# Splitting the held tables through PSUM copies, so that the low-part subtraction takes one SBUF input instead of two

A Trainium2 kernel in raw Bass, reviewed for correctness before it was run.

## The reference

~~~python
import numpy as np
import jax
import jax.numpy as jnp
def _softmax(x, axis=-1):
    return jax.nn.softmax(x, axis=axis)
def _gelu(x):
    return jax.nn.gelu(x, approximate=True)
def _silu(x):
    return jax.nn.silu(x)
def _sigmoid(x):
    return jax.nn.sigmoid(x)
def _layernorm(x, axis=-1, eps=1e-05):
    m = jnp.mean(x, axis=axis, keepdims=True)
    v = jnp.var(x, axis=axis, keepdims=True)
    return (x - m) / jnp.sqrt(v + eps)
def _scatter_add(tgt, idx, src, axis=0):
    return tgt.at[idx].add(src)
def _segment_sum(src, seg, n):
    return jax.ops.segment_sum(src, seg, n)
kernel_name = 'mk_dlrm_tower_d1_rec_r8_1a6e3d'
def setup_inputs(seed: int=0):
    np.random.seed(seed)
    _w = jnp.asarray
    def _rec_inputs():
        import jax
        import jax.numpy as jnp
        _tk = jax.random.key(seed)
        ids = jnp.stack([jax.random.randint(jax.random.fold_in(_tk, 200 + f), (2048,), 0, v, jnp.int32) for f, v in enumerate([1250, 1250, 1000, 1000, 1000, 1000, 1250, 125000, 12500, 1000, 1250, 12500, 1000, 1250, 12500, 1250, 12500, 1000, 12500, 12500, 12500, 1000, 1250, 1250, 1000, 1000])], axis=1)
        tbl_0 = 0.05 * jax.random.normal(jax.random.fold_in(_tk, 500 + 0), (1250, 128), jnp.float32)
        tbl_1 = 0.05 * jax.random.normal(jax.random.fold_in(_tk, 500 + 1), (1250, 128), jnp.float32)
        tbl_2 = 0.05 * jax.random.normal(jax.random.fold_in(_tk, 500 + 2), (1000, 128), jnp.float32)
        tbl_3 = 0.05 * jax.random.normal(jax.random.fold_in(_tk, 500 + 3), (1000, 128), jnp.float32)
        tbl_4 = 0.05 * jax.random.normal(jax.random.fold_in(_tk, 500 + 4), (1000, 128), jnp.float32)
        tbl_5 = 0.05 * jax.random.normal(jax.random.fold_in(_tk, 500 + 5), (1000, 128), jnp.float32)
        tbl_6 = 0.05 * jax.random.normal(jax.random.fold_in(_tk, 500 + 6), (1250, 128), jnp.float32)
        tbl_7 = 0.05 * jax.random.normal(jax.random.fold_in(_tk, 500 + 7), (125000, 128), jnp.float32)
        tbl_8 = 0.05 * jax.random.normal(jax.random.fold_in(_tk, 500 + 8), (12500, 128), jnp.float32)
        tbl_9 = 0.05 * jax.random.normal(jax.random.fold_in(_tk, 500 + 9), (1000, 128), jnp.float32)
        tbl_10 = 0.05 * jax.random.normal(jax.random.fold_in(_tk, 500 + 10), (1250, 128), jnp.float32)
        tbl_11 = 0.05 * jax.random.normal(jax.random.fold_in(_tk, 500 + 11), (12500, 128), jnp.float32)
        tbl_12 = 0.05 * jax.random.normal(jax.random.fold_in(_tk, 500 + 12), (1000, 128), jnp.float32)
        tbl_13 = 0.05 * jax.random.normal(jax.random.fold_in(_tk, 500 + 13), (1250, 128), jnp.float32)
        tbl_14 = 0.05 * jax.random.normal(jax.random.fold_in(_tk, 500 + 14), (12500, 128), jnp.float32)
        tbl_15 = 0.05 * jax.random.normal(jax.random.fold_in(_tk, 500 + 15), (1250, 128), jnp.float32)
        tbl_16 = 0.05 * jax.random.normal(jax.random.fold_in(_tk, 500 + 16), (12500, 128), jnp.float32)
        tbl_17 = 0.05 * jax.random.normal(jax.random.fold_in(_tk, 500 + 17), (1000, 128), jnp.float32)
        tbl_18 = 0.05 * jax.random.normal(jax.random.fold_in(_tk, 500 + 18), (12500, 128), jnp.float32)
        tbl_19 = 0.05 * jax.random.normal(jax.random.fold_in(_tk, 500 + 19), (12500, 128), jnp.float32)
        tbl_20 = 0.05 * jax.random.normal(jax.random.fold_in(_tk, 500 + 20), (12500, 128), jnp.float32)
        tbl_21 = 0.05 * jax.random.normal(jax.random.fold_in(_tk, 500 + 21), (1000, 128), jnp.float32)
        tbl_22 = 0.05 * jax.random.normal(jax.random.fold_in(_tk, 500 + 22), (1250, 128), jnp.float32)
        tbl_23 = 0.05 * jax.random.normal(jax.random.fold_in(_tk, 500 + 23), (1250, 128), jnp.float32)
        tbl_24 = 0.05 * jax.random.normal(jax.random.fold_in(_tk, 500 + 24), (1000, 128), jnp.float32)
        tbl_25 = 0.05 * jax.random.normal(jax.random.fold_in(_tk, 500 + 25), (1000, 128), jnp.float32)
        _rk = jax.random.fold_in(_tk, 7)
        r_dense_x = -0.000514642 + 1.00011 * jax.random.normal(jax.random.fold_in(_rk, 101), (2048, 128), jnp.float32)
        W_top1 = 0.0456912 * jax.random.normal(jax.random.fold_in(_tk, 801), (479, 512), jnp.float32)
        W_top2 = 0.0441942 * jax.random.normal(jax.random.fold_in(_tk, 802), (512, 256), jnp.float32)
        W_top3 = 0.0625 * jax.random.normal(jax.random.fold_in(_tk, 803), (256, 1), jnp.float32)
        b_top1 = jnp.zeros((512,), jnp.float32)
        b_top2 = jnp.zeros((256,), jnp.float32)
        return (r_dense_x, ids, tbl_0, tbl_1, tbl_2, tbl_3, tbl_4, tbl_5, tbl_6, tbl_7, tbl_8, tbl_9, tbl_10, tbl_11, tbl_12, tbl_13, tbl_14, tbl_15, tbl_16, tbl_17, tbl_18, tbl_19, tbl_20, tbl_21, tbl_22, tbl_23, tbl_24, tbl_25, W_top1, b_top1, W_top2, b_top2, W_top3)
    r_dense_x, ids, tbl_0, tbl_1, tbl_2, tbl_3, tbl_4, tbl_5, tbl_6, tbl_7, tbl_8, tbl_9, tbl_10, tbl_11, tbl_12, tbl_13, tbl_14, tbl_15, tbl_16, tbl_17, tbl_18, tbl_19, tbl_20, tbl_21, tbl_22, tbl_23, tbl_24, tbl_25, W_top1, b_top1, W_top2, b_top2, W_top3 = _rec_inputs()
    def _L0_rec_setup():
        import jax, jax.numpy as jnp
        import numpy as np
        F = 26
        D = 128
        B = 2048
        _TRIU_I, _TRIU_J = np.triu_indices(F + 1, k=1)
        _TRIU_I = jnp.asarray(_TRIU_I)
        _TRIU_J = jnp.asarray(_TRIU_J)
        key = jax.random.key(seed)
        k1, k2 = jax.random.split(key)
        sparse_x = jax.random.normal(k1, (B, F, D), dtype=jnp.float32)
        dense_x = jax.random.normal(k2, (B, D), dtype=jnp.float32)
        return {'sparse_x': sparse_x, 'dense_x': dense_x}
    _L0_rec_all = _L0_rec_setup()
    _L0_rec_in = {k: v for k, v in _L0_rec_all.items() if k in ()}
    del _L0_rec_all
    return {'r_dense_x': r_dense_x, 'ids': ids, 'tbl_0': tbl_0, 'tbl_1': tbl_1, 'tbl_2': tbl_2, 'tbl_3': tbl_3, 'tbl_4': tbl_4, 'tbl_5': tbl_5, 'tbl_6': tbl_6, 'tbl_7': tbl_7, 'tbl_8': tbl_8, 'tbl_9': tbl_9, 'tbl_10': tbl_10, 'tbl_11': tbl_11, 'tbl_12': tbl_12, 'tbl_13': tbl_13, 'tbl_14': tbl_14, 'tbl_15': tbl_15, 'tbl_16': tbl_16, 'tbl_17': tbl_17, 'tbl_18': tbl_18, 'tbl_19': tbl_19, 'tbl_20': tbl_20, 'tbl_21': tbl_21, 'tbl_22': tbl_22, 'tbl_23': tbl_23, 'tbl_24': tbl_24, 'tbl_25': tbl_25, 'W_top1': W_top1, 'b_top1': b_top1, 'W_top2': W_top2, 'b_top2': b_top2, 'W_top3': W_top3}
def reference(r_dense_x, ids, tbl_0, tbl_1, tbl_2, tbl_3, tbl_4, tbl_5, tbl_6, tbl_7, tbl_8, tbl_9, tbl_10, tbl_11, tbl_12, tbl_13, tbl_14, tbl_15, tbl_16, tbl_17, tbl_18, tbl_19, tbl_20, tbl_21, tbl_22, tbl_23, tbl_24, tbl_25, W_top1, b_top1, W_top2, b_top2, W_top3):
    import jax
    import jax.numpy as jnp
    def _L0_rec_ref(sparse_x, dense_x):
        import jax, jax.numpy as jnp
        import numpy as np
        F = 26
        D = 128
        B = 2048
        _TRIU_I, _TRIU_J = np.triu_indices(F + 1, k=1)
        _TRIU_I = jnp.asarray(_TRIU_I)
        _TRIU_J = jnp.asarray(_TRIU_J)
        combined = jnp.concatenate([sparse_x, dense_x[:, None, :]], axis=1)
        interact = jnp.einsum('bfd,bgd->bfg', combined, combined)
        return interact[:, _TRIU_I, _TRIU_J]
    e = jnp.stack([tbl_0[ids[:, 0]], tbl_1[ids[:, 1]], tbl_2[ids[:, 2]], tbl_3[ids[:, 3]], tbl_4[ids[:, 4]], tbl_5[ids[:, 5]], tbl_6[ids[:, 6]], tbl_7[ids[:, 7]], tbl_8[ids[:, 8]], tbl_9[ids[:, 9]], tbl_10[ids[:, 10]], tbl_11[ids[:, 11]], tbl_12[ids[:, 12]], tbl_13[ids[:, 13]], tbl_14[ids[:, 14]], tbl_15[ids[:, 15]], tbl_16[ids[:, 16]], tbl_17[ids[:, 17]], tbl_18[ids[:, 18]], tbl_19[ids[:, 19]], tbl_20[ids[:, 20]], tbl_21[ids[:, 21]], tbl_22[ids[:, 22]], tbl_23[ids[:, 23]], tbl_24[ids[:, 24]], tbl_25[ids[:, 25]]], axis=1)
    z = _L0_rec_ref(e, r_dense_x)
    z = z.reshape(z.shape[0], -1)
    h = jnp.concatenate([z, r_dense_x], axis=1)
    h = jnp.maximum(h @ W_top1 + b_top1, 0.0)
    h = jnp.maximum(h @ W_top2 + b_top2, 0.0)
    y = h @ W_top3
    return y
_drawn_inputs = setup_inputs
def setup_inputs(seed=0):
    import zlib
    import numpy as np
    out = dict(_drawn_inputs(seed))
    spreads = {'b_top1': (0.0, 0.1), 'b_top2': (0.0, 0.1)}
    factors = {}
    for name, (base, spread) in spreads.items():
        noise = np.random.default_rng([zlib.crc32(name.encode()), seed]).standard_normal(out[name].shape)
        drawn = base * np.exp(spread * noise) if base else spread * noise
        out[name] = jnp.asarray(drawn.astype(out[name].dtype))
    for name, factor in factors.items():
        out[name] = (out[name] * factor).astype(out[name].dtype)
    return out
~~~

## The kernel before

This version passed the check below.

~~~python
import concourse.bass as bass
from concourse import mybir
from contextlib import ExitStack
import math
def diagonals(features):
    wide = features - 1
    half = wide // 2
    short = (half - 1) // 3
    split = 2 * short + 1
    first = [1, short + 1, split + 1]
    rest = [(half + 1, 0, half), (split, 0, half), (split, half, half)]
    return [[(n * wide, first[c] + n, 0, wide) for n in range(short)] + [(short * wide, *rest[c])] for c in range(3)]
def pairs(features):
    out = []
    for chunk in diagonals(features):
        for _, d, first, rows in chunk:
            for i in range(first, first + rows):
                a, b = i, i + d
                if b >= features:
                    a, b = i + 1, b - features
                out.append((min(a, b), max(a, b)))
    return out
def dlrm_tower_kernel(nc, x_t, ids_g, ids_h, gathered, held, w1, b1, w2, b2, w3, out):
    fp32 = mybir.dt.float32
    f32r = mybir.dt.float32r
    i32 = mybir.dt.int32
    u32 = mybir.dt.uint32
    ALU = mybir.AluOpType
    ACT = mybir.ActivationFunctionType
    UC = x_t.shape[1]
    UNITS, NH = ids_h.shape[0], ids_h.shape[1] // UC
    D = gathered[0].shape[1]
    B = UNITS * UC
    NG = len(gathered)
    F = NG + 1 + NH
    DENSE = NG
    TILE = 128
    UNIT = UC // TILE
    S = 4
    SIDES = 2
    PAIR = S // SIDES
    M = PAIR * F
    SIDE = 128 // SIDES
    FR = F + 1
    ROWS_UP = SIDE * (SIDES - 1) + M + 1
    BANK = 512
    GB = 8
    BATCHES = UC // S // GB
    HALF = BATCHES // UNIT
    GROUPS = UC // S
    PAIRS = F * (F - 1) // 2
    ZC = 3
    ZR = PAIRS // ZC
    CHUNKS = diagonals(F)
    H1, H2 = w1.shape[1], w2.shape[1]
    N1, N2 = H1 // 128, H2 // 128
    HR = held.shape[0]
    HC = held.shape[1] // (NH * D)
    PIECES = 2
    PC = HC // PIECES
    SLOTS = NH
    PER_ROW = 2
    AHEAD = 2
    BANKS = [(f, min(4, NG - f)) for f in range(0, NG, 4)]
    NB = len(BANKS)
    NP = -(-NH // 2)
    RING = 3
    GRING = 2
    assert UNIT == 2 and N1 == 4 and N2 == 2 and NH % 2 == 0
    assert ZC * ZR == PAIRS and HR == 128 and PC * PIECES == HC and NH % PER_ROW == 0 and GB * M <= BANK
    def merged(*spans):
        at = [(start + (end - start) * (n + 0.5) / len(steps), m, n, step)
              for m, (steps, start, end) in enumerate(spans) for n, step in enumerate(steps)]
        return [step for *_, step in sorted(at)]
    HELD_BACK = [("l1", n) for n in range(N1)] + [("l2", n) for n in range(N2)]
    def steps(later, last=False):
        rows = [("rows", w) for w in range(UNIT * NB)]
        tables = [("held", o) for o in range(NH)]
        gram = [("gram", b) for b in range(BATCHES)]
        z = [("z", c) for c in range(ZC)] if later else []
        l1 = [("l1", n) for n in range(N1)] if later and not last else []
        l2 = [("l2", n) for n in range(N2)] + [("weigh", 0)] if later and not last else []
        l3 = [("l3", 0)] if later and not last else []
        following = [("next hot", (o, q)) for o in range(2) for q in range(PIECES)]
        found = []
        for step in merged((rows[:NB], 0.05, 0.8), (tables, 0, 1), ([("dense", 0)], 0.6, 0.8), (z, 0.58, 0.64),
                           (l1, 0.74, 1)):
            found.append(step)
            if step[0] == "held" and step[1] + 2 < NH:
                found += [("hot", (step[1] + 2, q)) for q in range(PIECES)]
        found += merged((rows[NB:], 0, 1), (gram[:HALF], 0.1, 1), (l2, 0, 0.7), (following[:PIECES], 0, 1))
        return found + [("parts", 0)] + merged((gram[HALF:], 0, 1), (l3, 0, 0.1), (following[PIECES:], 0, 1))
    def is_last(j):
        return j == UNITS - 1
    order = steps(False)
    ring = [(kind, k if kind == "rows" else k // 2) for kind, k in order
            if kind == "rows" or (kind == "held" and k % 2 == 0)]
    NE = len(ring)
    place = {bank: e for e, bank in enumerate(ring)}
    copies = [("dense", 0) if kind == "dense" else (kind, k) if kind == "rows" else (kind, k // 2) for kind, k in order
              if kind in ("rows", "dense") or (kind == "held" and k % 2 == 1)]
    def by_vector(kind, k):
        return False
    act_nth = {c: n for n, c in enumerate(c for c in copies if not by_vector(*c))}
    dve_nth = {c: n for n, c in enumerate(c for c in copies if by_vector(*c))}
    NA, NV = len(act_nth), len(dve_nth)
    def products_by_vector(b):
        return False
    GV = sum(products_by_vector(b) for b in range(BATCHES))
    GA = BATCHES - GV
    ctx = ExitStack()
    with ctx:
        placed_at = {}
        def sb(name, shape, dt):
            placed_at[name] = -(-nc.sbuf_base // 32) * 32
            return ctx.enter_context(nc.sbuf_tensor(name, shape, dt))
        def sem(name):
            return ctx.enter_context(nc.semaphore(name))
        gram = sb("gram", [ROWS_UP, PAIR, F, GROUPS], fp32)
        z_h = sb("z_h", [ZR, ZC, UC], f32r)
        z_l = sb("z_l", [ZR, ZC, UC], f32r)
        h1_h = sb("h1_h", [128, N1, UC], f32r)
        h1_x = sb("h1_x", [128, 2, UC], fp32)
        h2 = nc.alloc_sbuf_tensor_at("h2", [128, N2, UC], fp32, offset=placed_at["z_h"])
        y = nc.alloc_sbuf_tensor_at("y", [1, UC], fp32, offset=placed_at["h1_x"])
        def raw_and_low(name, shape, raw_shape=None, raw_name=None):
            low = sb(name, shape, f32r)
            return nc.alloc_sbuf_tensor_at(raw_name or name[:-1] + "raw", raw_shape or shape, fp32,
                                           offset=placed_at[name]), low
        idx = sb("idx", [128, B // TILE, NG], i32)
        emb = sb("emb", [128, UNIT, NG, D], fp32)
        z_raw, h1_l = raw_and_low("h1_l", [128, N1, UC], [ZR, ZC, UC], "z_raw")
        dense = sb("dense", [128, UC], fp32)
        ident = sb("ident", [128, 128], fp32)
        row_ids = sb("row_ids", [HR, HC], i32)
        ids_row = sb("ids_row", [128, SLOTS, UC], i32)
        hot = sb("hot", [HR, 2, HC, UC], f32r)
        late = {}
        late_at = placed_at["hot"]
        for name, shape, dt in (("z_raw", [ZR, ZC, UC], fp32), ("z_h", [ZR, ZC, UC], f32r), ("z_l", [ZR, ZC, UC], f32r),
                                ("den_h", [128, S, GROUPS], f32r), ("den_l", [128, S, GROUPS], f32r),
                                ("weigh", [128, 2, UC], fp32), ("y", [1, UC], fp32)):
            late[name] = nc.alloc_sbuf_tensor_at("late_" + name, shape, dt, offset=late_at)
            late_at += 4 * math.prod(shape[1:])
        assert late_at <= placed_at["hot"] + 4 * 2 * HC * UC
        held_h = sb("held_h", [HR, NH, HC, D], f32r)
        held_raw, held_l = raw_and_low("held_l", [HR, NH, HC, D])
        feat = sb("feat", [128, UC, F], fp32)
        feat_v = feat[:, :, :].rearrange("d b f -> d f b")
        den_h = sb("den_h", [128, S, GROUPS], f32r)
        den_l = sb("den_l", [128, S, GROUPS], f32r)
        w1z_h = sb("w1z_h", [ZR, ZC, H1], f32r)
        w1z_raw, w1z_l = raw_and_low("w1z_l", [ZR, ZC, H1])
        w1d_h = sb("w1d_h", [128, H1], f32r)
        w1d_raw, w1d_l = raw_and_low("w1d_l", [128, H1])
        w2_h = sb("w2_h", [128, N1, H2], f32r)
        w2_raw, w2_l = raw_and_low("w2_l", [128, N1, H2])
        w3_sb = sb("w3_sb", [128, N2], fp32)
        ones = sb("ones", [128, 1], fp32)
        b1_sb = sb("b1_sb", [128, N1], fp32)
        b2_sb = sb("b2_sb", [128, N2], fp32)
        weight_parts = [tuple(w[:, c, :] for w in (w1z_raw, w1z_h, w1z_l)) for c in range(ZC)]
        weight_parts += [tuple(w[:] for w in (w1d_raw, w1d_h, w1d_l))]
        weight_parts += [tuple(w[:, c:c + 2, :] for w in (w2_raw, w2_h, w2_l)) for c in range(0, N1, 2)]
        NW = len(weight_parts)
        products_dram = nc.dram_tensor("products_dram", [2, S, FR, F, GROUPS], fp32)
        def ps(name, shape):
            return ctx.enter_context(nc.psum_tensor(name, shape, fp32))
        ps_feat = ps("ps_feat", [128, RING, BANK])
        ps_gram = ps("ps_gram", [128, GRING, BANK])
        ps_mix = ps("ps_mix", [128, 2, BANK])
        ps_rows = ps("ps_rows", [128, 1, BANK])
        row_nums = ps_rows[0:HR, 0, 0:HC].bitcast(i32)
        first_ids_in = sem("first_ids_in")
        other_ids_in = sem("other_ids_in")
        rows_in = [[sem(f"rows_in{h}_{w}") for w in range(NB)] for h in range(UNIT)]
        ids_row_in = [sem(f"ids_row_in{p}") for p in range(NH // PER_ROW)]
        dense_in = sem("dense_in")
        held_in = [sem(f"held_in{o}") for o in range(NH)]
        weights_in = sem("weights_in")
        small_in = sem("small_in")
        cleared = sem("cleared")
        numbered = sem("numbered")
        rows_numbered = sem("rows_numbered")
        held_high = sem("held_high")
        held_split = sem("held_split")
        w_high = sem("w_high")
        w_split = sem("w_split")
        hot_made = sem("hot_made")
        hot_used = sem("hot_used")
        rows_full = sem("rows_full")
        held_full = sem("held_full")
        act_out = sem("act_out")
        dve_out = sem("dve_out")
        gram_done = sem("gram_done")
        gram_act = sem("gram_act")
        gram_dve = sem("gram_dve")
        gram_stored = sem("gram_stored")
        dense_high = sem("dense_high")
        dense_low = sem("dense_low")
        z_in = [sem(f"z_in{c}") for c in range(ZC)]
        z_high = sem("z_high")
        z_low = sem("z_low")
        l1_done = sem("l1_done")
        h1_full = sem("h1_full")
        h1_high = sem("h1_high")
        h1_low = sem("h1_low")
        l2_done = sem("l2_done")
        h2_made = sem("h2_made")
        first_weighed = sem("first_weighed")
        weighed = sem("weighed")
        l3_done = sem("l3_done")
        y_made = sem("y_made")
        y_out = sem("y_out")
        block = ctx.enter_context(nc.Block())
        def reached(eng, s, value):
            if value > 0:
                eng.wait_ge(s, value)
        def copied_out(eng, i, *bank):
            if bank in dve_nth:
                reached(eng, dve_out, i * NV + dve_nth[bank] + 1)
            else:
                reached(eng, act_out, i * NA + act_nth[bank] + 1)
        last_bank = {("l1", 0): (ps_feat, 0), ("l1", 1): (ps_feat, 1), ("l1", 2): (ps_feat, 2), ("l1", 3): (ps_gram, 0),
                     ("l2", 0): (ps_gram, 1), ("l2", 1): (ps_mix, 1), ("l3", 0): (ps_rows, 0)}
        mix = {("l1", 0): 0, ("l1", 1): 1, ("l1", 2): 0, ("l1", 3): 1, ("l2", 0): 0, ("l2", 1): 1, ("l3", 0): 0}
        def bank_of(j, kind, k):
            bank, slot = last_bank[kind, k] if is_last(j) else (ps_mix, mix[kind, k])
            return bank[:, slot, 0:UC]
        def products_out(eng, nth):
            if nth < 0:
                return
            i, b = nth // BATCHES, nth % BATCHES
            if products_by_vector(b):
                reached(eng, gram_dve, i * GV + sum(products_by_vector(c) for c in range(b + 1)))
            else:
                reached(eng, gram_act, i * GA + sum(not products_by_vector(c) for c in range(b + 1)))
        def products_copy(i, b):
            src = ps_gram[0:ROWS_UP, (i * BATCHES + b) % GRING, 0:GB * M].rearrange("p (g c) -> p c g", g=GB)
            return gram[:, :, :, b * GB:(b + 1) * GB].rearrange("p s j g -> p (s j) g"), src
        def slot_of(i, bank):
            return (i * NE + place[bank]) % RING
        def feature_bank(i, kind, k):
            if kind == "rows":
                h, (first, n) = k // NB, BANKS[k % NB]
                src = ps_feat[:, slot_of(i, (kind, k)), 0:n * TILE].rearrange("d (f b) -> d f b", f=n)
                return src, slice(first, first + n), slice(h * TILE, (h + 1) * TILE)
            if kind == "held":
                src = ps_feat[:, slot_of(i, (kind, k)), 0:2 * UC].rearrange("d (f b) -> d f b", f=2)
                return src, slice(DENSE + 1 + 2 * k, DENSE + 3 + 2 * k), slice(0, UC)
            return dense[:].unsqueeze(1), slice(DENSE, DENSE + 1), slice(0, UC)
        def z_of(j):
            return (late["z_raw"], late["z_h"], late["z_l"]) if is_last(j) else (z_raw, z_h, z_l)
        def dense_of(j):
            return (late["den_h"], late["den_l"]) if is_last(j) else (den_h, den_l)
        def weigh_of(j):
            return late["weigh"] if j == UNITS - 2 else h1_x
        def y_of(j):
            return late["y"] if j == UNITS - 2 else y
        def dense_cols():
            return dense[:].rearrange("d (g s) -> d s g", s=S)
        def load_table(eng, o):
            eng.dma_start(held_raw[:, o, :, :], held[:, o * HC * D:(o + 1) * HC * D].rearrange("p (c d) -> p c d", c=HC)
                          ).then_inc(held_in[o], 16)
        def store_products(eng, i, which):
            for s in which:
                side, within = divmod(s, PAIR)
                row = side * SIDE + within * F
                eng.dma_start(products_dram[i % 2, s, :, :, :], gram[row:row + FR, within, :, :]).then_inc(gram_stored, 16)
        def load_pairs(eng, i, which):
            for c, chunk in enumerate(CHUNKS):
                for p, d, row, rows in chunk[which]:
                    at = (i % 2) * S * FR * F * GROUPS + (row * (F + 1) + d) * GROUPS
                    eng.dma_start(z_of(i)[0][p:p + rows, c, :],
                                  bass.AP(products_dram, at, [[(F + 1) * GROUPS, rows], [FR * F * GROUPS, S], [1, GROUPS]])
                                  ).then_inc(z_in[c], 16)
        @block.sync
        def _(sp):
            def weights():
                for c in range(ZC):
                    sp.dma_start(w1z_raw[:, c, :], w1[c * ZR:(c + 1) * ZR, :]).then_inc(weights_in, 16)
                sp.dma_start(w1d_raw[:], w1[PAIRS:PAIRS + D, :]).then_inc(weights_in, 16)
                sp.dma_start(w2_raw[:], w2.rearrange("(c p) n -> p c n", p=128)).then_inc(weights_in, 16)
                sp.dma_start(w3_sb[:], w3[:, :]).then_inc(small_in, 16)
                sp.dma_start(b1_sb[:], b1[:, :]).then_inc(small_in, 16)
                sp.dma_start(b2_sb[:], b2[:, :]).then_inc(small_in, 16)
            def load_dense(i):
                reached(sp, dense_low, i)
                sp.dma_start(dense[:], x_t[i * D:(i + 1) * D, :]).then_inc(dense_in, 16)
            def load_ids_rows(i, p):
                reached(sp, hot_made, ((i - 1) * NH + (p + 1) * PER_ROW) * PIECES)
                sp.dma_start(ids_row[:, p * PER_ROW:(p + 1) * PER_ROW, :].rearrange("q o b -> q (o b)"),
                             ids_h[i:i + 1, p * PER_ROW * UC:(p + 1) * PER_ROW * UC].to_broadcast([128, PER_ROW * UC])
                             ).then_inc(ids_row_in[p], 16)
            def products_through_dram(i):
                sp.wait_ge(gram_act, (i + 1) * GA)
                reached(sp, gram_dve, (i + 1) * GV)
                store_products(sp, i, range(S // 2) if is_last(i) else range(S))
                sp.wait_ge(gram_stored, (i + 1) * S * 16)
                if is_last(i):
                    sp.wait_ge(hot_used, UNITS * NH)
                else:
                    reached(sp, l2_done, i * N2)
                load_pairs(sp, i, slice(0, 3) if is_last(i) else slice(None))
            def store_y(j):
                sp.wait_ge(y_made, j + 1)
                sp.dma_start(out[:, j * UC:(j + 1) * UC], y_of(j)[:]).then_inc(y_out, 16)
            sp.dma_start(idx[:, 0:UNIT, :], ids_g[:, 0:UNIT, :]).then_inc(first_ids_in, 16)
            load_ids_rows(0, 0)
            sp.wait_ge(held_in[0], 16)
            for o in range(AHEAD, NH):
                if o % PER_ROW == 0:
                    load_ids_rows(0, o // PER_ROW)
                load_table(sp, o)
                if o == AHEAD:
                    sp.dma_start(idx[:, UNIT:, :], ids_g[:, UNIT:, :]).then_inc(other_ids_in, 16)
            load_dense(0)
            for i in range(UNITS):
                if i == 0:
                    weights()
                if not is_last(i):
                    for p in range(NH // PER_ROW):
                        load_ids_rows(i + 1, p)
                    load_dense(i + 1)
                if i > 0 and not is_last(i):
                    store_y(i - 1)
                products_through_dram(i)
            store_y(UNITS - 2)
            store_y(UNITS - 1)
            sp.wait_ge(y_out, 16 * UNITS)
        @block.gpsimd
        def _(pool):
            nc.gpsimd.iota(row_ids[:], pattern=[[1, HC]], base=0, channel_multiplier=HC).then_inc(numbered, 1)
            pool.wait_ge(cleared, 1)
            nc.gpsimd.affine_select(out=ident[:], in_=ident[:], compare_op=ALU.not_equal, fill=1.0, base=0,
                                    pattern=[[-1, 128]], channel_multiplier=1).then_inc(numbered, 1)
            def gather(i):
                for h in range(UNIT):
                    for w, (first, count) in enumerate(BANKS):
                        reached(pool, rows_full, (i - 1) * UNIT * NB + h * NB + w + 1)
                        for f in range(first, first + count):
                            table = gathered[f]
                            pool.indirect_dma_start(
                                emb[:, h, f, :], None, table,
                                bass.IndirectOffsetOnAxis(
                                    ap=idx[:, i * UNIT + h, f:f + 1].bitcast(u32), axis=0),
                            ).then_inc(rows_in[h][w], 16)
            pool.wait_ge(first_ids_in, 16)
            gather(0)
            pool.wait_ge(other_ids_in, 16)
            for i in range(1, UNITS):
                gather(i)
        @block.tensor
        def _(pe):
            def bank_free(i, bank):
                nth = i * NE + place[bank] - RING
                if nth >= 0:
                    copied_out(pe, nth // NE, *ring[nth % NE])
            def rows(i, k):
                h, w = k // NB, k % NB
                first, count = BANKS[w]
                bank_free(i, ("rows", k))
                pe.wait_ge(rows_in[h][w], 16 * count * (i + 1))
                for f in range(count):
                    ins = nc.tensor.transpose(ps_feat[:, slot_of(i, ("rows", k)), f * TILE:(f + 1) * TILE],
                                              emb[:, h, first + f, :], ident[:])
                ins.then_inc(rows_full, 1)
            def table(i, o):
                n = i * NH + o
                if o % 2 == 0:
                    bank_free(i, ("held", o // 2))
                if i == 0:
                    pe.wait_ge(held_split, o + 1)
                dst = ps_feat[:, slot_of(i, ("held", o // 2)), (o % 2) * UC:(o % 2 + 1) * UC]
                for c in range(HC):
                    if c % PC == 0:
                        pe.wait_ge(hot_made, n * PIECES + c // PC + 1)
                    nc.tensor.matmul(dst, held_h[:, o, c, :], hot[:, n % 2, c, :], start=c == 0, stop=False)
                    ins = nc.tensor.matmul(dst, held_l[:, o, c, :], hot[:, n % 2, c, :], start=False, stop=c == HC - 1)
                ins.then_inc(hot_used, 1)
            def products(i, b):
                if b % HALF == 0:
                    h = b // HALF
                    tile = [c for c in copies if c[0] != "rows" or c[1] // NB <= h]
                    for out_of, count, nths in ((act_out, NA, act_nth), (dve_out, NV, dve_nth)):
                        mine = [nths[c] for c in tile if c in nths]
                        if mine:
                            pe.wait_ge(out_of, i * count + max(mine) + 1)
                nth = i * BATCHES + b
                products_out(pe, nth - GRING)
                for g in range(GB):
                    for side in range(SIDES):
                        b0 = (b * GB + g) * S + side * PAIR
                        two = feat[:, b0:b0 + PAIR, :].rearrange("d s f -> d (s f)")
                        ins = nc.tensor.matmul(ps_gram[side * SIDE:side * SIDE + M, nth % GRING, g * M:(g + 1) * M],
                                               two, two, start=True, stop=True)
                ins.then_inc(gram_done, 1)
            def three(w_high, w_low, v_high, v_low):
                return [(w_high, v_high), (w_high, v_low), (w_low, v_high)]
            def l2_terms(k, c):
                n = slice(k * 128, (k + 1) * 128)
                return three(w2_h[:, c, n], w2_l[:, c, n], h1_h[:, c, :], h1_l[:, c, :])
            def l1_chunk(j, k, c):
                n = slice(k * 128, (k + 1) * 128)
                if c == 0:
                    terms = three(w1d_h[:, n], w1d_l[:, n], *(part[:, :, :] for part in dense_of(j)))
                else:
                    terms = three(w1z_h[:, c - 1, n], w1z_l[:, c - 1, n], *(part[:, c - 1, :] for part in z_of(j)[1:]))
                for m, term in enumerate(terms):
                    ins = nc.tensor.matmul(bank_of(j, "l1", k), *term, start=c == 0 and m == 0,
                                           stop=c == ZC and m == 2)
                if c == ZC:
                    ins.then_inc(l1_done, 1)
            def mix_free(j, kind, k):
                if kind == "l1" and k == 0:
                    reached(pe, y_made, j)
                elif kind == "l1" and k == 1:
                    reached(pe, h2_made, j * N2)
                elif kind == "l1":
                    pe.wait_ge(h1_high, j * N1 + k - 1)
                elif kind == "l2":
                    pe.wait_ge(h1_high, j * N1 + 3 + k)
                else:
                    pe.wait_ge(h2_made, j * N2 + 1)
            def later(j, kind, k):
                if not is_last(j):
                    mix_free(j, kind, k)
                if kind == "l1":
                    if k == 0:
                        pe.wait_ge(dense_low, j + 1)
                        pe.wait_ge(w_split, NW)
                    for c in range(ZC + 1):
                        if k == 0 and c > 0:
                            pe.wait_ge(z_low, j * ZC + c)
                        l1_chunk(j, k, c)
                elif kind == "l2":
                    for c in range(N1 - 1):
                        if k == 0:
                            pe.wait_ge(h1_low, j * N1 + c + 1)
                        for m, term in enumerate(l2_terms(k, c)):
                            nc.tensor.matmul(bank_of(j, "l2", k), *term, start=c == 0 and m == 0, stop=False)
                    if k == N2 - 1:
                        pe.wait_ge(h1_low, (j + 1) * N1)
                        for other in range(N2):
                            for m, term in enumerate(l2_terms(other, N1 - 1)):
                                ins = nc.tensor.matmul(bank_of(j, "l2", other), *term, start=False, stop=m == 2)
                            ins.then_inc(l2_done, 1)
                elif kind == "l3" and is_last(j):
                    o = bank_of(j, kind, k)
                    for c in range(N2):
                        pe.wait_ge(h2_made, j * N2 + c + 1)
                        ins = nc.tensor.matmul(o[0:1, :], w3_sb[:, c:c + 1], h2[:, c, :], start=c == 0, stop=c == N2 - 1)
                    ins.then_inc(l3_done, 1)
                elif kind == "l3":
                    pe.wait_ge(weighed, j + 1)
                    nc.tensor.matmul(bank_of(j, kind, k)[0:1, :], ones[:], weigh_of(j)[:, 1, :], start=True, stop=True
                                     ).then_inc(l3_done, 1)
            def unit(i):
                for kind, k in steps(i > 0, is_last(i)):
                    if kind == "rows":
                        rows(i, k)
                    elif kind == "held":
                        table(i, k)
                    elif kind == "gram":
                        products(i, k)
                    elif kind in ("l1", "l2", "l3"):
                        later(i - 1, kind, k)
            pe.wait_ge(numbered, 2)
            pe.wait_ge(cleared, 3)
            unit(0)
            pe.wait_ge(small_in, 48)
            for i in range(1, UNITS):
                unit(i)
            j = UNITS - 1
            for kind, k in HELD_BACK:
                later(j - 1, kind, k)
            products_out(pe, (j + 1) * BATCHES - 1)
            products_out(pe, (j + 1) * BATCHES - 2)
            pe.wait_ge(dense_low, j + 1)
            for n in range(N1):
                l1_chunk(j, n, 0)
            for c in range(ZC):
                pe.wait_ge(z_low, j * ZC + c + 1)
                for n in range(N1):
                    l1_chunk(j, n, c + 1)
            later(j - 1, "l3", 0)
            pe.wait_ge(h2_made, j * N2)
            for n in range(N2):
                later(j, "l2", n)
            later(j, "l3", 0)
        @block.scalar
        def _(act):
            def table_high(o):
                act.wait_ge(held_in[o], 16)
                nc.scalar.copy(held_h[:, o, :, :], held_raw[:, o, :, :]).then_inc(held_high, 1)
            def weights_high(n):
                if n == 0:
                    act.wait_ge(weights_in, 16 * (ZC + 2))
                raw, high, _ = weight_parts[n]
                nc.scalar.copy(high, raw).then_inc(w_high, 1)
            def features(i, kind, k):
                if (kind, k) not in act_nth:
                    return
                if kind == "dense":
                    act.wait_ge(dense_in, 16 * (i + 1))
                    reached(act, gram_done, i * BATCHES)
                elif kind == "rows":
                    act.wait_ge(rows_full, i * UNIT * NB + k + 1)
                else:
                    act.wait_ge(hot_used, i * NH + 2 * k + 2)
                src, f, b = feature_bank(i, kind, k)
                nc.scalar.copy(feat_v[:, f, b], src).then_inc(act_out, 1)
            def dense_part(i):
                if is_last(i):
                    act.wait_ge(hot_used, UNITS * NH)
                else:
                    reached(act, l1_done, i * N1)
                nc.scalar.copy(dense_of(i)[0][:], dense_cols()).then_inc(dense_high, 1)
            def products(i, b):
                if products_by_vector(b):
                    return
                if b < 2:
                    reached(act, gram_stored, i * S * 16)
                act.wait_ge(gram_done, i * BATCHES + b + 1)
                nc.scalar.copy(*products_copy(i, b)).then_inc(gram_act, 1)
            def later(j, kind, k):
                if kind == "z":
                    act.wait_ge(z_in[k], 16 * len(CHUNKS[k]) * (j + 1))
                    if not is_last(j):
                        reached(act, l1_done, j * N1)
                        reached(act, weighed, j)
                    raw, high, _ = z_of(j)
                    nc.scalar.copy(high[:, k, :], raw[:, k, :]).then_inc(z_high, 1)
                elif kind == "l1":
                    act.wait_ge(h1_full, j * N1 + k + 1)
                    nc.scalar.activation(h1_h[:, k, :], bank_of(j, kind, k), ACT.Relu, bias=b1_sb[:, k:k + 1]
                                         ).then_inc(h1_high, 1)
                elif kind == "l2" and k == N2 - 1:
                    for n in range(N2):
                        act.wait_ge(l2_done, j * N2 + n + 1)
                        nc.scalar.activation(h2[:, n, :], bank_of(j, "l2", n), ACT.Relu,
                                             bias=b2_sb[:, n:n + 1]).then_inc(h2_made, 1)
            def unit(i):
                for kind, k in steps(i > 0, is_last(i)):
                    if kind in ("rows", "dense"):
                        features(i, kind, k)
                    elif kind == "held" and k % 2 == 1:
                        features(i, kind, k // 2)
                    elif kind == "gram":
                        products(i, k)
                        if i == 0 and k == 0:
                            for n in range(NW):
                                weights_high(n)
                    elif kind == "parts":
                        dense_part(i)
                    elif kind in ("z", "l1", "l2"):
                        later(i - 1, kind, k)
                    elif kind == "hot" and k[1] == 0 and i == 0 and k[0] + 1 < NH:
                        table_high(k[0] + 1)
            for o in range(AHEAD):
                load_table(act, o)
            act.wait_ge(cleared, 2)
            nc.scalar.copy(h1_x[:, 1, 0:1], ones[:])
            for o in range(3):
                table_high(o)
            unit(0)
            act.wait_ge(small_in, 48)
            for i in range(1, UNITS):
                unit(i)
            act.wait_ge(gram_act, UNITS * GA)
            reached(act, gram_dve, UNITS * GV)
            store_products(act, UNITS - 1, range(S // 2, S))
            for kind, k in HELD_BACK:
                if kind == "l1":
                    later(UNITS - 2, kind, k)
            act.wait_ge(gram_stored, UNITS * S * 16)
            load_pairs(act, UNITS - 1, slice(3, None))
            later(UNITS - 2, "l2", N2 - 1)
            for c in range(ZC):
                later(UNITS - 1, "z", c)
            for n in range(N1):
                later(UNITS - 1, "l1", n)
            later(UNITS - 1, "l2", N2 - 1)
        @block.vector
        def _(dve):
            nc.vector.memset(ident[:], 0.0).then_inc(cleared, 1)
            nc.vector.memset(ones[:], 1.0).then_inc(cleared, 1)
            nc.vector.memset(ps_gram[:], 0.0).then_inc(cleared, 1)
            def table_low(o):
                dve.wait_ge(held_high, o + 1)
                nc.vector.tensor_tensor(held_l[:, o, :, :], held_raw[:, o, :, :], held_h[:, o, :, :].bitcast(fp32),
                                        ALU.subtract).then_inc(held_split, 1)
            def weights_low(n):
                dve.wait_ge(w_high, n + 1)
                raw, high, low = weight_parts[n]
                nc.vector.tensor_tensor(low, raw, high.bitcast(fp32), ALU.subtract).then_inc(w_split, 1)
            def one_hot(i, o, q):
                n = i * NH + o
                if q == 0:
                    dve.wait_ge(ids_row_in[o // PER_ROW], 16 * (i + 1))
                    reached(dve, hot_used, n - 1)
                chunks = slice(q * PC, (q + 1) * PC)
                nc.vector.tensor_tensor(hot[:, n % 2, chunks, :],
                                        bass.AP(ids_row, (n % SLOTS) * UC, [[SLOTS * UC, HR], [0, PC], [1, UC]]),
                                        row_nums[:, chunks].unsqueeze(2).to_broadcast([HR, PC, UC]),
                                        ALU.is_equal).then_inc(hot_made, 1)
            def features(i, kind, k):
                if (kind, k) not in dve_nth:
                    return
                dve.wait_ge(rows_full, i * UNIT * NB + k + 1)
                src, f, b = feature_bank(i, kind, k)
                nc.vector.tensor_copy(feat_v[:, f, b], src).then_inc(dve_out, 1)
            def dense_part(i):
                dve.wait_ge(dense_high, i + 1)
                high, low = dense_of(i)
                nc.vector.tensor_tensor(low[:], dense_cols(), high[:].bitcast(fp32), ALU.subtract
                                        ).then_inc(dense_low, 1)
            def products(i, b):
                if not products_by_vector(b):
                    return
                if b < 2:
                    reached(dve, gram_stored, i * S * 16)
                dve.wait_ge(gram_done, i * BATCHES + b + 1)
                nc.vector.tensor_copy(*products_copy(i, b)).then_inc(gram_dve, 1)
            def weigh(j):
                dve.wait_ge(h2_made, (j + 1) * N2)
                to = weigh_of(j)
                nc.vector.tensor_scalar(to[:, 0, :], h2[:, 0, :], w3_sb[:, 0:1], None, ALU.mult
                                        ).then_inc(first_weighed, 1)
                dve.wait_ge(first_weighed, j + 1)
                nc.vector.scalar_tensor_tensor(to[:, 1, :], h2[:, 1, :], w3_sb[:, 1:2], to[:, 0, :],
                                               ALU.mult, ALU.add).then_inc(weighed, 1)
            def h1_lower(j, k):
                dve.wait_ge(h1_high, j * N1 + k + 1)
                dve.wait_ge(h1_full, j * N1 + k + 1)
                nc.vector.tensor_tensor(h1_l[:, k, :], h1_x[:, k % 2, :], h1_h[:, k, :].bitcast(fp32),
                                        ALU.subtract).then_inc(h1_low, 1)
            def later(j, kind, k):
                if kind == "z":
                    dve.wait_ge(z_high, j * ZC + k + 1)
                    raw, high, low = z_of(j)
                    nc.vector.tensor_tensor(low[:, k, :], raw[:, k, :], high[:, k, :].bitcast(fp32),
                                            ALU.subtract).then_inc(z_low, 1)
                elif kind == "l1":
                    dve.wait_ge(l1_done, j * N1 + k + 1)
                    if k == 0:
                        reached(dve, y_out, 16 * min(j, UNITS - 2))
                    if k >= 2:
                        dve.wait_ge(h1_low, j * N1 + k - 1)
                    nc.vector.tensor_scalar(h1_x[:, k % 2, :], bank_of(j, kind, k), b1_sb[:, k:k + 1], 0.0, ALU.add, ALU.max
                                            ).then_inc(h1_full, 1)
                    if k >= 1:
                        h1_lower(j, k - 1)
                    if k == N1 - 1:
                        h1_lower(j, k)
                elif kind == "weigh":
                    dve.wait_ge(h1_low, (j + 1) * N1)
                    weigh(j)
                elif kind == "l3":
                    dve.wait_ge(l3_done, j + 1)
                    nc.vector.tensor_copy(y_of(j)[:].rearrange("o (g s) -> o s g", s=S),
                                          bank_of(j, kind, k)[0:1, :].rearrange("o (s g) -> o s g", s=S)).then_inc(y_made, 1)
            def unit(i):
                for kind, k in steps(i > 0, is_last(i)):
                    if kind == "hot":
                        if i == 0 and k[1] == 0:
                            table_low(k[0])
                        one_hot(i, *k)
                        if i == 1 and k[1] == PIECES - 1 and k[0] - 2 < NW:
                            weights_low(k[0] - 2)
                    elif kind == "next hot":
                        if not is_last(i):
                            one_hot(i + 1, *k)
                    elif kind in ("rows", "dense"):
                        features(i, kind, k)
                    elif kind == "parts":
                        dense_part(i)
                    elif kind == "gram":
                        products(i, k)
                    elif kind in ("z", "l1", "weigh", "l3"):
                        later(i - 1, kind, k)
            dve.wait_ge(numbered, 1)
            nc.vector.tensor_copy(row_nums, row_ids[:]).then_inc(rows_numbered, 1)
            dve.wait_ge(rows_numbered, 1)
            for o in range(2):
                for q in range(PIECES):
                    one_hot(0, o, q)
                table_low(o)
            unit(0)
            dve.wait_ge(small_in, 48)
            for i in range(1, UNITS):
                unit(i)
            for kind, k in HELD_BACK:
                if kind == "l1":
                    later(UNITS - 2, kind, k)
            for c in range(ZC):
                later(UNITS - 1, "z", c)
            later(UNITS - 2, "weigh", 0)
            for n in range(N1):
                later(UNITS - 1, "l1", n)
            later(UNITS - 2, "l3", 0)
            later(UNITS - 1, "l3", 0)
SAMPLES = 256
HELD = 10
def kernel(**inputs):
    import numpy as _np
    import concourse.bacc as _bacc
    from concourse import mybir as _mybir
    from concourse.bass_utils import run_bass_kernel_spmd as _run
    lay = {name: _np.asarray(a) for name, a in inputs.items()}
    nt = lay["ids"].shape[1]
    fewest = min(lay[f"tbl_{t}"].shape[0] for t in range(nt))
    held = [t for t in range(nt) if lay[f"tbl_{t}"].shape[0] == fewest][:HELD]
    gathered = [t for t in range(nt) if t not in held]
    place = gathered + [nt] + held
    row = {}
    for a in range(nt + 1):
        for b in range(a + 1, nt + 1):
            row[a, b] = len(row)
    order = [row[tuple(sorted((place[a], place[b])))] for a, b in pairs(nt + 1)]
    order += list(range(len(row), lay["W_top1"].shape[0]))
    assert sorted(order) == list(range(lay["W_top1"].shape[0]))
    lay["W_top1"] = lay["W_top1"][order]
    lay["ids_h"] = lay["ids"][:, held].reshape(-1, SAMPLES, HELD).transpose(0, 2, 1).reshape(-1, HELD * SAMPLES)
    short = -fewest % 128
    lay["held"] = _np.concatenate([_np.pad(lay.pop(f"tbl_{t}"), ((0, short), (0, 0))).reshape(128, -1) for t in held], 1)
    lay["ids"] = lay["ids"][:, gathered].reshape(-1, 128, len(gathered)).transpose(1, 0, 2)
    dim = lay["r_dense_x"].shape[1]
    lay["dense_t"] = lay.pop("r_dense_x").reshape(-1, SAMPLES, dim).transpose(0, 2, 1).reshape(-1, SAMPLES)
    for name in ("b_top1", "b_top2", "W_top3"):
        lay[name] = lay[name].reshape(-1, 128).T
    nc = _bacc.Bacc("TRN2", target_bir_lowering=False, num_devices=1)
    arrays, ap = {}, {}
    for name, a in lay.items():
        a = _np.ascontiguousarray(a)
        arrays[f"in_{name}"] = a
        ap[name] = nc.dram_tensor(f"in_{name}", a.shape, _mybir.dt.from_np(a.dtype), kind="ExternalInput").ap()
    rows = lay["ids_h"].shape[0] * SAMPLES
    out = nc.dram_tensor("out_y", (1, rows), _mybir.dt.float32, kind="ExternalOutput").ap()
    dlrm_tower_kernel(nc, ap["dense_t"], ap["ids"], ap["ids_h"], [ap[f"tbl_{t}"] for t in gathered],
                      ap["held"], ap["W_top1"], ap["b_top1"], ap["W_top2"],
                      ap["b_top2"], ap["W_top3"], out)
    r = _run(nc, [arrays], core_ids=[0])
    return r.results[0]["out_y"].reshape(rows, 1)
~~~

## The change

The low parts of held tables 2 to 9 are meant to be computed with the raw table read from PSUM. The vector subtract then has one SBUF input and stays off the read interface it shares with GpSimd while the gathers are generated. The scalar engine copies each raw table into the `ps_mix` or `ps_gram` banks, which hold nothing live at that point of the first unit, alternating by table parity. A new semaphore `raw_copied` hands each copy to the vector engine, and `held_split` hands the banks back. Tables 0 and 1 keep the direct SBUF form.

~~~diff
--- before.py
+++ after.py
@@ -60,8 +60,9 @@
     PC = HC // PIECES
     SLOTS = NH
     PER_ROW = 2
     AHEAD = 2
+    DIRECT = 2
     BANKS = [(f, min(4, NG - f)) for f in range(0, NG, 4)]
     NB = len(BANKS)
     NP = -(-NH // 2)
     RING = 3
@@ -169,8 +170,9 @@
         ps_feat = ps("ps_feat", [128, RING, BANK])
         ps_gram = ps("ps_gram", [128, GRING, BANK])
         ps_mix = ps("ps_mix", [128, 2, BANK])
         ps_rows = ps("ps_rows", [128, 1, BANK])
+        ps_raw = [banks[0:HR, :, :].rearrange("p n d -> p (n d)") for banks in (ps_mix, ps_gram)]
         row_nums = ps_rows[0:HR, 0, 0:HC].bitcast(i32)
         first_ids_in = sem("first_ids_in")
         other_ids_in = sem("other_ids_in")
         rows_in = [[sem(f"rows_in{h}_{w}") for w in range(NB)] for h in range(UNIT)]
@@ -183,8 +185,9 @@
         numbered = sem("numbered")
         rows_numbered = sem("rows_numbered")
         held_high = sem("held_high")
         held_split = sem("held_split")
+        raw_copied = sem("raw_copied")
         w_high = sem("w_high")
         w_split = sem("w_split")
         hot_made = sem("hot_made")
         hot_used = sem("hot_used")
@@ -379,8 +382,10 @@
                     ins = nc.tensor.matmul(dst, held_l[:, o, c, :], hot[:, n % 2, c, :], start=False, stop=c == HC - 1)
                 ins.then_inc(hot_used, 1)
             def products(i, b):
                 if b % HALF == 0:
+                    if i == 0:
+                        pe.wait_ge(held_split, NH)
                     h = b // HALF
                     tile = [c for c in copies if c[0] != "rows" or c[1] // NB <= h]
                     for out_of, count, nths in ((act_out, NA, act_nth), (dve_out, NV, dve_nth)):
                         mine = [nths[c] for c in tile if c in nths]
@@ -489,8 +494,13 @@
                 later(j, "l2", n)
             later(j, "l3", 0)
         @block.scalar
         def _(act):
+            def table_raw(o):
+                if o - 2 >= DIRECT:
+                    act.wait_ge(held_split, o - 1)
+                act.wait_ge(held_in[o], 16)
+                nc.scalar.copy(ps_raw[o % 2], held_raw[:, o, :, :].rearrange("p c d -> p (c d)")).then_inc(raw_copied, 1)
             def table_high(o):
                 act.wait_ge(held_in[o], 16)
                 nc.scalar.copy(held_h[:, o, :, :], held_raw[:, o, :, :]).then_inc(held_high, 1)
             def weights_high(n):
@@ -556,14 +566,17 @@
                     elif kind in ("z", "l1", "l2"):
                         later(i - 1, kind, k)
                     elif kind == "hot" and k[1] == 0 and i == 0 and k[0] + 1 < NH:
                         table_high(k[0] + 1)
+                        table_raw(k[0] + 1)
             for o in range(AHEAD):
                 load_table(act, o)
             act.wait_ge(cleared, 2)
             nc.scalar.copy(h1_x[:, 1, 0:1], ones[:])
             for o in range(3):
                 table_high(o)
+                if o >= DIRECT:
+                    table_raw(o)
             unit(0)
             act.wait_ge(small_in, 48)
             for i in range(1, UNITS):
                 unit(i)
@@ -587,10 +600,16 @@
             nc.vector.memset(ones[:], 1.0).then_inc(cleared, 1)
             nc.vector.memset(ps_gram[:], 0.0).then_inc(cleared, 1)
             def table_low(o):
                 dve.wait_ge(held_high, o + 1)
-                nc.vector.tensor_tensor(held_l[:, o, :, :], held_raw[:, o, :, :], held_h[:, o, :, :].bitcast(fp32),
-                                        ALU.subtract).then_inc(held_split, 1)
+                if o < DIRECT:
+                    nc.vector.tensor_tensor(held_l[:, o, :, :], held_raw[:, o, :, :], held_h[:, o, :, :].bitcast(fp32),
+                                            ALU.subtract).then_inc(held_split, 1)
+                else:
+                    dve.wait_ge(raw_copied, o - DIRECT + 1)
+                    nc.vector.tensor_tensor(held_l[:, o, :, :].rearrange("p c d -> p (c d)"), ps_raw[o % 2],
+                                            held_h[:, o, :, :].rearrange("p c d -> p (c d)").bitcast(fp32),
+                                            ALU.subtract).then_inc(held_split, 1)
             def weights_low(n):
                 dve.wait_ge(w_high, n + 1)
                 raw, high, low = weight_parts[n]
                 nc.vector.tensor_tensor(low, raw, high.bitcast(fp32), ALU.subtract).then_inc(w_split, 1)
~~~

## The check

The check is the build for the chip, then a run in the instruction-level simulator with its race detector on. The run must end, and the outputs must be finite and agree with the reference within bounds. The ways it can end:

A. it passes
B. a data race: two accesses to the same memory (SBUF, PSUM or DRAM) that nothing orders, a PSUM bank conflict among them
C. a semaphore race: a wait that different increments can meet, or an increment or clear that is not ordered with a wait and can change what the wait sees
D. deadlock or hang: instructions wait on each other for ever, whether the build finds the cycle, the simulator stops, or the run times out
E. NaN or inf turns up in an output or on the way
F. wrong values: finite, but they differ from the reference by more than the check allows
G. a read of memory that was never written or still holds another tile's data, or an access out of bounds
H. the build refuses the kernel: no space, an operand or instruction that the hardware rules do not allow, or a check of the builder such as low-precision accumulation
I. the chip stops the program with an error

## The review, before the run

Sizes: `held` is 128 rows by 10·8·128, so HC = 8 and D = 128. One raw table is 1024 fp32 per partition, exactly the two banks of `ps_mix` or `ps_gram`. Even tables go to `ps_mix` and odd tables to `ps_gram`.

**Counts.** `table_raw` runs for o = 2 in the prologue. It runs for o = 3..9 at steps `("hot", (2..8, 0))`. That makes eight increments of `raw_copied`. `table_low(o)` waits for `o - DIRECT + 1`, which is 1 for table 2 and 8 for table 9. This is correct.

**Bank reuse between tables.** From o = 4 on, ACT waits `held_split >= o - 1`, meaning `table_low(o-2)` has finished with the same banks. This is correct. Neighbouring tables use different banks, so ACT writing and DVE reading do not collide.

**Deadlock.** At `hot (k,0)` ACT needs `table_low(k-1)`. DVE runs that one hot step earlier, and it needs the copy made two hot steps earlier. PE's `table(0, o)` already waits `held_split` o+1, so the new wait for NH before `products(0, 0)` adds no cycle.

**Handover to matmuls.** `pe.wait_ge(held_split, NH)` covers the last reads of `ps_gram` and `ps_mix`. Layer 1 in unit 1 follows in PE order.

**In-place write.** `held_l` aliases `held_raw`. The `raw_copied` wait puts ACT's read of `held_raw[o]` before DVE's overwrite.

**Operands and numerics.** `table_low` now has one PSUM and one SBUF tensor input, both fp32, in matching 2-D shapes. The scalar copy of fp32 loses nothing. Rows 54–63 and 118 of `ps_gram` now hold finite table values instead of zeros. They are copied to `gram`, but the host's permutation assert shows that no pair reads them.

**First write of each bank pair.** Nothing touches `ps_mix` before `table_raw(2)`. `ps_gram` has an earlier writer: DVE's third instruction, `nc.vector.memset(ps_gram[:], 0.0).then_inc(cleared, 1)`, which brings `cleared` to 3. The first ACT write to it is `table_raw(3)`. The guard `if o - 2 >= DIRECT` skips the `held_split` wait there, since 1 < 2.

The other ACT waits before that copy do not help:
- `act.wait_ge(cleared, 2)` covers only `ident` and `ones`.
- `held_in[0]` and `held_in[1]` come from ACT's own DMAs.
- `held_in[2]` and `held_in[3]` come from SP DMAs. SP has waited only on `held_in[0]`; its `hot_made` targets for unit 0 run from −16 to 0, so `reached` skips them.

None of these descends from the `ps_gram` memset.

A later ordering through PE, which does wait `cleared` 3, would come with `rows_full`. The step order rules it out: `held 0` lies at 0.05 and is followed at once by `hot (2,0)`, while `rows 0` lies at 0.144. ACT therefore issues `table_raw(3)` before its first wait on PE.

Two engines thus write the same two PSUM banks with no semaphore path between them. In practice the memset of 1024 elements should end well before the table DMAs and six scalar copies, so values would likely come out right. That is timing rather than ordering, and a detector that follows semaphores should report it. The Trainium skill's PSUM page requires accesses by different engines to one bank and quadrant to be guarded by a semaphore. Waiting for `cleared` 3 on ACT would close the gap.

Least trusted place: `table_raw(3)` into `ps_gram` against the memset.

Chances: A 24%, B 70%, C 1%, D 1%, E 0.5%, F 1%, G 1%, H 1%, I 0.5%.

Forecast: B

## The result

The version failed with a data race.

~~~text
PsumBankConflict: PSUM bank conflict (core 0): Activation WRITE(ps_gram) and the earlier DVE WRITE(ps_gram) both use PSUM bank 3, partitions 0-31, and nothing orders them: the earlier instruction is DVE instruction #3 and engine Activation is only synchronized with DVE instructions through #2. Two engines may not access one 2048-byte PSUM bank within the same 32-partition quadrant at the same time, reads included and whether or not their bytes overlap (here partitions 0-127 on DVE and 0-127 on Activation): the bank is one single-ported RAM per partition and the hardware does not arbitrate. On trn2 the NEFF runs to completion and NRT reports TRAINIUM_NC_ERROR_TYPE_PSUM_COLLISION (NRT_EXEC_COMPLETED_WITH_ERR, code 1004), a colliding read can return corrupted data and a colliding Activation or DVE write is mostly dropped; measured for every pairing of a PE write, an Activation read or write and a DVE read or write in one block, clean across quadrants and across banks. Order the two with a semaphore wait, or put them on different banks. (neuron-cc's scheduler fences such pairs, in a pass concourse does not run; Tile serializes the accesses to each PSUM bank.)
Prior Instruction I-5525 : DVE Memset out=[dt.float32@ps_gram_set:[[1024, 128], [1, 1024]]] mode=Const constant=0  update:S[cleared]++1
Current Instruction I-4904 : ACT TensorCopy wait:S[held_in3]>=16 out=[dt.float32@ps_gram_set:[[1024, 128], [1, 1024]]] in=[dt.float32@held_raw_59_set+3072:[[10240, 128], [1, 1024]]]  update:S[raw_copied]++1
~~~

## The repair

A later version passed the same check. Against the failing version:

~~~diff
--- before.py
+++ after.py
@@ -570,7 +570,7 @@
                         table_raw(k[0] + 1)
             for o in range(AHEAD):
                 load_table(act, o)
-            act.wait_ge(cleared, 2)
+            act.wait_ge(cleared, 3)
             nc.scalar.copy(h1_x[:, 1, 0:1], ones[:])
             for o in range(3):
                 table_high(o)
~~~

## Why

The fault is a new access to `ps_gram` placed ahead of every wait that used to order ACT behind the vector engine's clearing of those banks.

The vector program begins with three memsets, each adding one to `cleared`: `ident`, then `ones`, then `nc.vector.memset(ps_gram[:], 0.0).then_inc(cleared, 1)`. The `ps_gram` memset is therefore DVE instruction #3 and brings `cleared` to 3. ACT waits on `cleared` only with `act.wait_ge(cleared, 2)`, which covers `ident` and `ones`. The tool says the same: Activation "is only synchronized with DVE instructions through #2".

Before the change this was enough. ACT's first access to `ps_gram` was the read in `products(0, 0)`, after `act.wait_ge(gram_done, i * BATCHES + b + 1)`. PE raises `gram_done` only after its own `pe.wait_ge(cleared, 3)`, so ACT was ordered behind the memset through PE.

The change lets ACT write the banks much earlier. `ps_raw` is built from `(ps_mix, ps_gram)` and is indexed by `o % 2`, so odd tables go to `ps_gram`. Tables 0 and 1 are direct and table 2 uses `ps_mix`, so the first such write is table 3. The message confirms it: the copy waits for `held_in3`, and its source offset 3072 is 3 × 1024 elements.

That copy is issued at step `("hot", (2, 0))` of unit 0, which follows `("held", 0)` at once. With NB = 4, the first `rows` step sits at 0.05 + 0.75 × 0.5 / 4 = 0.144, after `held 0` at 0.05. ACT has thus not yet waited on anything from PE.

The waits ACT has made by then do not descend from the memset:
- `if o - 2 >= DIRECT` is 1 >= 2 for table 3, so the `held_split` wait is skipped.
- `held_in[o]` is raised by DMAs issued by ACT itself or by SP, and SP has not waited on the memset by then.

Two engines therefore write the same banks in all four quadrants with no order between them. The tool reports bank 3, the first bank of `ps_gram` after the three of `ps_feat`.

The repair has one line: `act.wait_ge(cleared, 3)` in ACT's prologue. All three increments come from the vector engine's in-order stream, so the value 3 is reached only when the memset of `ps_gram` has completed. The wait stands before every `table_raw`. This is a real ordering, not a silenced check, and the version with it passed. A wait for 3 placed only before the copy of table 3 should also be enough; that is not run.

The repair leaves all other lines of the change alone: `raw_copied`, the `held_split` wait inside `table_raw`, PE's `pe.wait_ge(held_split, NH)`, and the new form of `table_low`. The passing run shows that they did not need changing. `ps_mix` needed no such wait because nothing writes it earlier.

The evidence does not settle whether the two writes would overlap in time. It also does not show whether moving the subtraction's input to PSUM makes the kernel faster, or what the longer prologue wait costs.

## On a chip

It can do harm on a chip if the two writes overlap: the Trainium skill's PSUM page says that two engines in one bank and quadrant raise `PSUM_COLLISION`, and that a colliding ScalarE or VectorE write is mostly dropped. By the code, a copy that landed before the memset would be zeroed, which would make the low part of table 3 the negative of its high part. Nothing shown tells whether the timing would bring either about; the memset is issued at the very start and the copy waits for a table load.

## The review in hindsight

The forecast was right, and the review named the exact pair: `table_raw(3)` into `ps_gram` against the memset. The deciding step was to ask, for each bank pair, who had written it before the first new write, and then to go through every wait ACT had made by that point. The counts were worked out: `cleared` at 2 against 3, the guard `1 < 2`, and SP's `hot_made` targets from −16 to 0. Placing `held 0` at 0.05 and `rows 0` at 0.144 closed off a rescue through PE. The repair the review proposed is the one that passed.

One sentence is weaker than the rest. The review says that values "would likely come out right", but it gives no times for the memset or the table loads, and no run shows them. It does say that this would be timing rather than ordering.

## What to carry to other kernels

When a change borrows a PSUM bank that is idle at that point, find the bank's last earlier access by each engine, start-up memsets included, and name the wait that orders the new access behind it. A wait on a counter that one engine raises in order covers only the increments up to its value, so count which instruction brings the counter there. An engine that was ordered through a third engine loses that order when its first access moves ahead of the wait on that engine. In a PSUM bank the rule holds per bank and quadrant for any two engines, reads included.
